# A change to a kernel

A Trainium2 kernel in raw Bass. Each change is traced through the code before it is run; then its result is given, and at the end why.

## The inputs

From the reference program:

~~~python
kernel_name = 'mk_sandwich_d1_jaxref_r8_4d51bd'
~~~

The reference program's inputs, by name, type and shape:

~~~text
L0_attn_x: float32 [4, 512, 128]
L0_attn_Wq: float32 [128, 128]
L0_attn_Wk: float32 [128, 128]
L0_attn_Wv: float32 [128, 128]
L0_attn_Wo: float32 [128, 128]
L0_ffn_w_ln1: float32 [128]
L0_ffn_Wq: float32 [128, 1024]
L0_ffn_Wkva: float32 [128, 48]
L0_ffn_Wkvb: float32 [16, 512]
L0_ffn_Wo: float32 [1024, 128]
L0_ffn_w_ln2: float32 [128]
L0_ffn_Wgate: float32 [128, 8]
L0_ffn_expert_bias: float32 [8]
L0_ffn_Wg: float32 [8, 128, 64]
L0_ffn_Wu: float32 [8, 128, 64]
L0_ffn_Wd: float32 [8, 64, 128]
L0_ffn_sWg: float32 [1, 128, 64]
L0_ffn_sWu: float32 [1, 128, 64]
L0_ffn_sWd: float32 [1, 64, 128]
~~~

## The kernel

This version passes the check below. Parts that the changes do not touch are left out, as marked.

~~~python
from contextlib import ExitStack
import concourse.bass as bass
from concourse import mybir
F32 = mybir.dt.float32
F32R = mybir.dt.float32r
BF16 = mybir.dt.bfloat16
ALU = mybir.AluOpType
ACT = mybir.ActivationFunctionType
AX = mybir.AxisListType
P = 128
B, T, C = 4, 512, 128
NT = T // P
H = 16
G, HG = 4, 4
D1 = C // H
NOPE, ROPE, LAT = 32, 32, 16
D2 = NOPE + ROPE
DK2 = LAT + ROPE
E, I = 8, 64
EPS = 1e-5
# ... lines 21 to 25 left out
UNITS = 10
# ... lines 27 to 36 left out
NG = G * len(PHASES)
LAYER = [PHASES[n // G][0] for n in range(NG)]
SEQ = [PHASES[n // G][1] for n in range(NG)]
# ... lines 40 to 42 left out
def beside():
# ... lines 44 to 46 left out
    def row(b, *stages):
        out = []
        for (n, h), name, part in stages:
            out.append((n, h, name, b, part))
            if name in ("o1y", "lnb", "route"):
                out.append((*divmod(HG * n + h + 1, HG), name + "2", b, part))
        return out
# ... lines 54 to 61 left out
    plan = [(n - 1, int(n > 0), "turnmax", n, 0) for n in range(NG)]
# ... lines 63 to 84 left out
    plan += row(1, ((9, 1), "o1T", 0), ((9, 3), "o1y", 0), ((10, 2), "lna", 0), ((11, 0), "lna2", 0), ((11, 2), "lnb", 0),
                ((12, 0), "x2T", 0), ((12, 1), "kst", 0), ((12, 1), "latv", 0), ((12, 2), "qabs", 0),
                ((12, 3), "qabs", 1), ((12, 3), "kst2", 0), ((13, 0), "ropeA", 0), ((13, 0), "ropeA", 1), ((13, 1), "ropeB", 0), ((13, 2), "ropeB", 1),
                ((13, 2), "ropeA", 2), ((13, 2), "ropeA", 3), ((13, 3), "ropeB", 2), ((14, 0), "ropeB", 3), ((16, 3), "load2", 0), ((17, 0), "load2", 1),
                ((17, 1), "load2", 2), ((17, 2), "load2", 3))
    plan += row(2, ((13, 0), "o1T", 0), ((13, 1), "o1y", 0), ((14, 0), "lna", 0), ((14, 2), "lna2", 0), ((15, 0), "lnb", 0),
                ((15, 2), "x2T", 0), ((15, 3), "qabs", 0), ((16, 0), "qabs", 1), ((16, 1), "kst", 0),
                ((16, 2), "latv", 0), ((16, 2), "kst2", 0), ((17, 0), "ropeA", 0), ((17, 0), "ropeA", 1), ((17, 1), "ropeB", 0), ((17, 2), "ropeB", 1),
                ((17, 2), "ropeA", 2), ((17, 2), "ropeA", 3), ((17, 3), "ropeB", 2), ((18, 0), "ropeB", 3), ((21, 0), "load2", 0), ((22, 0), "load2", 1),
                ((23, 0), "load2", 2), ((24, 0), "load2", 3))
    plan += row(0, ((20, 0), "experts_in", 0))
    plan += row(0, ((18, 1), "o2T", 0), ((18, 2), "o2y", 0), ((19, 0), "rms2", 0), ((20, 1), "x3T", 0), ((20, 2), "logit", 0),
                ((20, 3), "route", 0), ((20, 3), "shared", 0), ((21, 1), "pairA", 0), ((21, 3), "combT", 0),
                ((22, 0), "pairB", 0), ((22, 2), "pairA", 1), ((22, 3), "pairB", 1), ((23, 1), "pairA", 2),
                ((23, 2), "pairB", 2), ((24, 3), "pairA", 3), ((25, 0), "pairB", 3), ((25, 1), "y3", 0), ((25, 3), "fin", 0))
    plan += row(3, ((21, 0), "o1T", 0), ((21, 1), "o1y", 0), ((21, 3), "lna", 0), ((22, 1), "lna2", 0), ((22, 3), "lnb", 0),
                ((23, 0), "x2T", 0), ((23, 1), "qabs", 0), ((23, 2), "qabs", 1), ((23, 2), "ropeA", 0), ((23, 2), "ropeA", 1), ((23, 3), "ropeB", 0), ((24, 0), "ropeB", 1),
                ((24, 0), "ropeA", 2), ((24, 0), "ropeA", 3), ((24, 1), "ropeB", 2),
                ((24, 1), "kst", 0), ((24, 2), "latv", 0), ((24, 2), "kst2", 0), ((24, 3), "ropeB", 3), ((25, 0), "load2", 0), ((26, 0), "load2", 1),
                ((27, 0), "load2", 2), ((28, 0), "load2", 3))
# ... lines 105 to 116 stand in the diff
TAKES = {"turnmax": (1, 0, 0, 0), "x1T": (1, 0, 0, 0), "q1": (2, 0, 1, 0), "k1": (0, 0, 1, 0), "v1": (1, 0, 0, 0), "wprod": (2, 0, 0, 0),
         "wturn": (1, 0, 0, 0), "ln1": (0, 1, 0, 0), "ln1n": (0, 0, 0, 1), "o1T": (1, 0, 0, 0), "o1y": (1, 0, 0, 0), "o1y2": (0, 1, 0, 0),
         "lna2": (0, 1, 0, 0), "lnb": (0, 0, 0, 1), "x2T": (1, 0, 0, 0), "kst": (2, 0, 1, 0),
         "latv": (1, 0, 0, 0), "qabs": (1, 0, 0, 0), "ropeA": (2, 0, 1, 0), "ropeA2": (0, 0, 1, 0), "o2T": (2, 0, 0, 0), "o2y": (1, 1, 0, 0),
         "rms2": (0, 0, 0, 1), "x3T": (1, 0, 0, 0), "logit": (1, 0, 0, 0), "combT": (1, 0, 0, 0), "shared": (1, 0, 0, 0),
         "pairA": (2, 0, 0, 0), "pairB": (1, 0, 0, 0), "y3": (1, 1, 0, 0)}
BANK0, NORM0, JOB0, TILE0, TURN_OF = {}, {}, {}, {}, []
_n = [0, 0, 0, 0]
for _, _, _stage, _b, _part in BESIDE:
    BANK0[_stage, _b, _part], NORM0[_stage, _b], JOB0[_stage, _b, _part], TILE0[_stage, _b] = _n
    if _stage in ("x1T", "x2T", "x3T"):
        TURN_OF.append(_n[0])
    _takes = "ropeA2" if _stage == "ropeA" and _part % 2 else _stage
    _n = [a + t for a, t in zip(_n, TAKES.get(_takes, (0, 0, 0, 0)))]
# ... lines 131 to 137 stand in the diff
GATED_BEFORE, _u = {}, None
for _, _, _stage, _b, _part in BESIDE:
    if _stage in ("shared", "pairA"):
        GATED_BEFORE[_stage, _b, _part] = _u
        _u = BANK0[_stage, _b, _part] + TAKES[_stage][0] - 1
QTILE = {}
for _, _, _stage, _b, _part in BESIDE:
    if _stage in ("qabs", "ropeB"):
        QTILE[_stage, _b, _part] = len(QTILE)
SCALE_OF, TURN_ORDER, _k = {}, {}, 0
for _, _, _stage, _b, _ in BESIDE:
    if _stage in ("ln1", "o1y2", "lna2", "o2y", "y3"):
        _k += 1
        SCALE_OF[{"ln1": "ln1n", "o1y2": "lna", "lna2": "lnb", "o2y": "rms2", "y3": "fin"}[_stage], _b] = _k
        _k += _stage == "lna2"
    if _stage in ("ln1n", "lnb", "rms2"):
        TURN_ORDER[_stage, _b] = len(TURN_ORDER)
ONT_AFTER, _k = {}, 0
for _, _, _stage, _b, _ in BESIDE:
# ... lines 157 to 159 left out
def block_program(nc, x, wqkv, wo1, wkva, wq_nope, wq_rope, wkvb, wo2, ln1w, ln2w, wgate, gbias, wgu, wgu_s, wd,
                  wd_s, ident, masks, rope1, ropek, ropeq, rank, expert_rows, out):
    with ExitStack() as ctx:
        def sb(name, shape, dt=F32):
            return ctx.enter_context(nc.sbuf_tensor(name, shape, dt))
        def sem(name):
            return ctx.enter_context(nc.semaphore(name))
# ... lines 167 to 187 left out
        xs = [sb(f"x{b}", [P, NT, C]) for b in range(B)]
        xn = sb("xn", [P, NT, C])
        y_b = sb("y_b", [P, NT, C])
        stats = sb("stats", [P, NT, 6])
        mv = [sb(f"mv{k}", [P, NT, 2]) for k in range(4)]
        ve = [sb(f"ve{k}", [P, NT]) for k in range(4)]
        rstd = [sb(f"rstd{k}", [P, NT]) for k in range(4)]
        nmean = [sb(f"nmean{k}", [P, NT]) if k != 2 else None for k in range(4)]
        sq = sb("sq", [P, NT])
        rstd_xn, nmean_xn = sb("rstd_xn", [P, NT]), sb("nmean_xn", [P, NT])
        sums = sb("sums", [P, NT])
# ... lines 199 to 210 left out
        NM = sb("NM", [P, NT, H])
# ... lines 212 to 216 left out
        OT = sb("OT", [P, T])
# ... lines 218 to 233 left out
        y_c = k_flat[:, 0:T].rearrange("p (t c) -> p t c", t=NT)
# ... lines 235 to 246 left out
        hres = [sb("hres0", [P, NT, C])[:], room1[:, 3 * T:4 * T].rearrange("p (t c) -> p t c", t=NT),
# ... lines 248 to 251 left out
        ps = ctx.enter_context(nc.psum_tensor("ps", [P, 8, T], F32))
        ST0, BK_O = 2, 5
        loaded_first, loaded_qkv, loaded, x_loaded = sem("loaded_first"), sem("loaded_qkv"), sem("loaded"), sem("x_loaded")
        x0_loaded, x1_loaded, wuv_ready = sem("x0_loaded"), sem("x1_loaded"), sem("wuv_ready")
        loaded_rope, ones_ready, zeros_ready = sem("loaded_rope"), sem("ones_ready"), sem("zeros_ready")
        loaded_late = sem("loaded_late")
        consts_ready, cleared = sem("consts_ready"), sem("cleared")
        dve_step, pool_step = sem("dve_step"), sem("pool_step")
        score_fill, fill_read = sem("score_fill"), sem("fill_read")
        rec_ready = sem("rec_ready")
        m_step, m_copied = sem("m_step"), sem("m_copied")
        m_stacked = [sem(f"m_stacked{g}") for g in range(G)]
        st_ready, exp_done = sem("st_ready"), sem("exp_done")
        causal = sem("causal")
        pv, ot_ready, o_turned, on_ready = sem("pv"), sem("ot_ready"), sem("o_turned"), sem("on_ready")
        bank_full = sem("bank_full")
        bank_read = [sem(f"bank_read{k}") for k in range(8)]
        y_normed, yc_normed, hres_ready, scale_ready = sem("y_normed"), sem("yc_normed"), sem("hres_ready"), sem("scale_ready")
        var_ready, xn_ready, x1_ready = sem("var_ready"), sem("xn_ready"), sem("x1_ready")
        xT1_ready, xT2_ready, xT3_ready = sem("xT1_ready"), sem("xT2_ready"), sem("xT3_ready")
        terms_ready, whole_ready = sem("terms_ready"), [sem("whole_ready0"), sem("whole_ready1")]
        job_done = [sem("job_done0"), sem("job_done1")]
        high1, middle1, rest1, low1 = ([sem(f"{name}{k}") for k in range(2)] for name in ("high1", "middle1", "rest1", "low1"))
        blocks_zero = sem("blocks_zero")
        stored1 = sem("stored1")
        stack1_late, loaded_blocks, queries_zero = sem("stack1_late"), sem("loaded_blocks"), sem("queries_zero")
        loaded_erow = sem("loaded_erow")
        stack1_in = [sem(f"stack1_in{g}") for g in range(G)]
        vc_ready, v1_ready, v2_ready = sem("vc_ready"), sem("v1_ready"), sem("v2_ready")
        k_high, k_low = sem("k_high"), sem("k_low")
        ont_ready, y_ready = sem("ont_ready"), sem("y_ready")
        q_high, q_low = sem("q_high"), sem("q_low")
        q_stored = [sem("q_stored0"), sem("q_stored1")]
        stack2_in = [sem(f"stack2_in{g}") for g in range(G)]
        gate_in, gate_exp, comb_ready, ct_high, ct_low = (sem("gate_in"), sem("gate_exp"), sem("comb_ready"),
# ... lines 287 to 292 stand in the diff
        LOADS = ((wo1_sb[:], wo1[:]), (ln1w_sb[:], ln1w[:]), (wkva_sb[:], wkva[:]), (wqr_sb[:], wq_rope[:, 0]),
                 (ropek_sb[:], ropek[:]), (ropeq_sb[0:P // 2], odd_rows), (ropeq_sb[P // 2:P], odd_rows), (ln2w_sb[:], ln2w[:]),
                 (wgate_sb[:], wgate[:]), (gbias_sb[:], gbias[:]), (rank_sb[:], rank[:]))
        BLOCK_LOADS = []
        for h in range(HG):
# ... lines 298 to 305 left out
        def was_read(u):
            return bank_read[BANK[u]], USE[u] + 1
# ... lines 308 to 319 left out
        def _(sp):
            x_seq = x.rearrange("(b n p) c -> b p n c", b=B, p=P)
            out_seq = out.rearrange("(b n p) c -> b p n c", b=B, p=P)
            sp.dma_start(xs[0][:], x_seq[0]).then_inc(x0_loaded, 16)
            for dst, src in FIRST_LOADS:
                sp.dma_start(dst, src).then_inc(loaded_first, 16)
            sp.dma_start(wqkv_sb[:], wqkv[:, 0:5:2]).then_inc(loaded_qkv, 16)
            sp.dma_start(xs[1][:], x_seq[1]).then_inc(x1_loaded, 16)
            for dst, src in ROPE_LOADS:
                sp.dma_start(dst, src).then_inc(loaded_rope, 16)
            def load_erow(b, _):
                sp.dma_start(erow_sb, expert_rows[:]).then_inc(loaded_erow, 16)
            def rest(b, _):
                for k in range(2, B):
                    sp.dma_start(xs[k][:], x_seq[k]).then_inc(x_loaded, 16)
                for dst, src in LOADS:
                    sp.dma_start(dst, src).then_inc(loaded, 16)
            def turnmax(m, _):
                g = m % G
                sp.wait_ge(m_copied, m + 1)
# ... lines 340 to 351 left out
            def load1(b, g):
                sp.wait_ge(stored1, STORED1 * (b + 1))
                if b == 0:
                    sp.wait_ge(consts_ready, STACK_ZEROS)
                    sp.wait_ge(cleared, QUERY_ZEROS)
                else:
                    sp.wait_ge(st_ready, UNITS * (first_group(1, b - 1) + g + 1))
                if b == g == 0:
                    for lo, arrived in ((0, stack1_in[0]), (2, stack1_late)):
                        rows = [[2 * H * T, 3 * D1], [0, 3], [1, 2 * T]]
                        sp.dma_start(QS1[0:72, lo:lo + 2, :], bass.AP(scr_1, lo * T, rows)).then_inc(arrived, 16)
                    return
                heads = slice(HG * g, HG * g + HG)
                first = 10 * b * P + HG * g
                rows = [[2 * H * T, 3 * D1], [0, 3], [1, HG * T]]
                sp.dma_start(QS1[0:72, heads, :], bass.AP(scr_1, first * T, rows)).then_inc(stack1_in[g], 16)
                rows = [[2 * H * T, 3 * D1], [2 * P * T, 3], [1, HG * T]]
                sp.dma_start(KS1[0:72, heads, :], bass.AP(scr_1, (first + H) * T, rows)).then_inc(stack1_in[g], 16)
            def store2(stage):
                def _(b, part):
                    c = QTILE[stage, b, part]
                    sp.wait_ge(q_low, c + 1)
# ... lines 374 to 377 left out
            def load2(b, g):
                pair = 2 * (g // 2)
                tiles = [QTILE["qabs", b, 0], QTILE["qabs", b, 1], QTILE["ropeB", b, pair], QTILE["ropeB", b, pair + 1]]
                for k in range(2):
                    sp.wait_ge(q_stored[k], 16 * max([c // 2 + 1 for c in tiles if c % 2 == k] + [1]))
                if b == 0:
                    sp.wait_ge(cleared, LAYER2)
                    sp.wait_ge(queries_zero, G)
                else:
                    sp.wait_ge(st_ready, UNITS * (first_group(2, b - 1) + g + 1))
                heads = slice(HG * g, HG * g + HG)
                for a in range(2):
                    for t in range(2):
                        sp.dma_start(QS2[DK2 * a + 8 * t:DK2 * a + 8 * t + 8, heads, :].bitcast(F32),
                                     scr_2[b, t, a].rearrange("(r h) t -> r h t", h=H)[:, heads, :])\
                          .then_inc(stack2_in[g], 16)
                    for odd in range(2):
                        rows = scr_2[b, 2 + pair + odd, a, 64 * (g % 2):64 * (g % 2) + 64]
                        sp.dma_start(QS2[DK2 * a + LAT + odd:DK2 * a + DK2:2, heads, :].bitcast(F32),
                                     rows.rearrange("(h i) t -> i h t", h=HG)).then_inc(stack2_in[g], 16)
            def experts_in(b, _):
                sp.wait_ge(st_ready, UNITS * (first_group(1, B - 1) + G))
# ... lines 400 to 410 stand in the diff
                zeros = OT[:].bitcast(BF16)
                for _ in range(count):
                    pe.matmul(ps[:, BK_O, :], zeros[:, 0:P], zeros[:, 0:T], start=True, stop=True)
            def warm(k, _):
                if k == 0:
                    pe.wait_ge(zeros_ready, 1)
                keep_busy((24, 4, 4, 10, 12)[k])
            def products(dst, n, h, i, k, first, alone):
                if LAYER[n] == 1:
                    return pe.matmul(dst, QS1[0:MROW, h, P * i:P * i + P], KS1[0:MROW, h, 0:P * k], start=first, stop=alone,
                                     skip_group_check=not alone)
                return pe.matmul(dst, QS2[0:MROW, h, P * i:P * i + P], K1[0:MROW, SEQ[n] % 2, 0:P * k], start=first,
                                 stop=alone, skip_group_check=not alone)
            def fills_of(hh):
                return 2 * hh + hh // 2, 2 + hh % 2 + hh // 3
            def scores_for_max(n, hh, i):
# ... lines 427 to 432 left out
                for j in range(heads):
                    mm = products(bank[:, w * j:w * j + w], n, h - heads + 1 + j, 3 - i, 4 - i, j == 0, heads == 1)
                if heads > 1:
                    last = bank.rearrange("p (a k) -> p a k", a=heads)[:, :, w - P:w]
                    mm = pe.matmul(last, identb[:], below[:, 3 * P:T].unsqueeze(1).to_broadcast([P, heads, P]), start=False,
                                   stop=True, skip_group_check=True)
                mm.then_inc(score_fill, 1)
# ... lines 440 to 444 left out
            def scores_t2(bank, n, j, i):
                heads = slice(HG * (n % G), HG * (n % G) + HG)
                for keys in (K1, K2):
                    mm = pe.matmul(bank.rearrange("p (h q) -> p h q", h=HG), keys[:, SEQ[n] % 2, P * j:P * j + P],
                                   QS2[:, heads, P * i:P * i + P], start=(keys is K1), stop=(keys is K2))
                return mm
            def scores_for_exp(n, hh, i):
# ... lines 452 to 462 left out
                if LAYER[n] == 2:
                    mm = scores_t2(bank, n, *BLOCKS2[u % UNITS])
                else:
                    tiles = (((0, T, h, 0),), ((0, 3 * P, h, 1), (3 * P, T, h, 3)),
                             ((0, 256, h - 1, 2), (256, T, h, 2)))[i]
                    for lo, hi, head, j in tiles:
                        mm = scores_t1(bank[:, lo:hi], head, j)
                mm.then_inc(st_ready, 1)
            def values(n, j):
# ... lines 472 to 478 left out
                for hh in range(HG):
# ... lines 480 to 490 left out
                    mm = pe.matmul(out, v, p, start=(j == 0), stop=(j == NT - 1), skip_group_check=True)
                if j == NT - 1:
                    mm.then_inc(pv, 1)
            def turn_out(n):
                pe.wait_ge(ot_ready, n + 1)
                for t in range(NT):
                    mm = pe.transpose(ps[:, BK_O, P * t:P * t + P], OT[:, P * t:P * t + P], ident_sb[:])
                mm.then_inc(o_turned, 1)
            def main(n, hh):
                if hh == 0 and n + 2 < NG:
                    m = n + 2
                    if m == 0:
                        pe.wait_ge(consts_ready, CONSTS)
                        for k in range(2):
                            pe.wait_ge(bank_read[k], PRE_BANKS.count(k))
# ... lines 506 to 521 left out
            def bank(u):
                if USE[u]:
                    pe.wait_ge(bank_read[BANK[u]], USE[u])
                return ps[:, bank_of(u), :]
            def turnmax(n, _):
                pe.wait_ge(m_step, MSTEPS[n + 1])
                dst = bank(BANK0["turnmax", n, 0])
                for t in range(NT):
                    if LAYER[n] == 1:
                        mm = pe.transpose(dst[0:3 * HG, :].bitcast(BF16)[:, P * t:P * t + P],
                                          MB[:, t, :, :].rearrange("p a h -> p (a h)"), identb[:])
                    else:
                        mm = pe.transpose(dst[0:2 * HG, P * t:P * t + P],
                                          MF[:, t, :, :].bitcast(F32).rearrange("p a h -> p (a h)"), ident_sb[:])
                mm.then_inc(bank_full, 1)
            def turn_tile(stage):
                def _(b, part):
                    u = BANK0[stage, b, part]
                    if u == 0:
                        pe.wait_ge(loaded_first, ALL_FIRST)
# ... lines 542 to 547 stand in the diff
            def project(u, w, xT, rows=P):
                pe.matmul(bank(u)[0:rows, :], w, xT, start=True, stop=True).then_inc(bank_full, 1)
            def q1(b, _):
                if b == 0:
                    pe.wait_ge(wuv_ready, 2)
# ... lines 553 to 555 left out
            def v1(b, _):
# ... lines 557 to 559 left out
                for t in range(NT):
                    mm = pe.matmul(dst[:, P * t:P * t + P], xT1[:, P * t:P * t + P], wqkv_sb[:, 2, :], start=True, stop=True)
                mm.then_inc(bank_full, 1)
            def wprod(b, _):
                u = BANK0["wprod", 0, 0]
                pe.wait_ge(loaded_blocks, ALL_BLOCKS)
                for k, w in enumerate((wqn_sb, wo2_sb)):
                    dst = bank(u + k)
                    for g in range(G):
                        mm = pe.matmul(dst[:, 0:H * LAT].rearrange("c (h g r) -> c g h r", h=HG, g=G)[:, g], w[:, g, :],
                                       wkvb_sb[:, g], start=True, stop=True)
                    mm.then_inc(bank_full, 1)
            def wturn(b, _):
# ... lines 573 to 575 left out
                for a in range(2):
                    mm = pe.transpose(dst[:, P * a:P * a + P], wco_t[:, a, :], ident_sb[:])
                mm.then_inc(bank_full, 1)
            def o1T(b, _):
# ... lines 580 to 583 left out
                for t in range(NT):
                    mm = pe.transpose(dst[:, P * t:P * t + P], ON1[:, t, :], ident_sb[:])
                mm.then_inc(bank_full, 1)
            def outputs(stage, ready, weights):
                def _(b, part):
                    pe.wait_ge(ont_ready, ready(b))
                    dst = bank(BANK0[stage, b, 0])
                    for t in range(NT):
# ... lines 592 to 597 stand in the diff
                pe.wait_ge(xT2_ready, b + 1)
                for k in range(2):
                    project(BANK0["kst", b, 0] + k, wkva_sb[:, k, :], xT2[:])
            def latv(b, _):
                pe.wait_ge(xT2_ready, b + 1)
                dst = bank(BANK0["latv", b, 0])
                for t in range(NT):
                    mm = pe.matmul(dst[:, LAT * t:LAT * t + LAT], xT2[:, P * t:P * t + P], wkva_sb[:, 0, 0:LAT], start=True,
                                   stop=True)
                mm.then_inc(bank_full, 1)
# ... lines 608 to 610 left out
            def ropeA(b, part):
# ... lines 612 to 617 left out
            def o2T(b, _):
                pe.wait_ge(on_ready, first_group(2, b) + G)
                for a in range(2):
                    dst = bank(BANK0["o2T", b, 0] + a)
                    for t in range(NT):
                        mm = pe.transpose(dst[:, P * t:P * t + P], ON2[:, t, P * a:P * a + P], ident_sb[:])
                    mm.then_inc(bank_full, 1)
            def logit(b, _):
                pe.wait_ge(xT3_ready, b + 1)
                dst = bank(BANK0["logit", b, 0])
                for t in range(NT):
                    mm = pe.matmul(dst[:, E * t:E * t + E], xT3[:, P * t:P * t + P], wgate_sb[:], start=True, stop=True)
                mm.then_inc(bank_full, 1)
            def shared(b, _):
                pe.wait_ge(loaded_late, 16 * len(LATE_LOADS))
                project(BANK0["shared", b, 0], wgus_sb, xT3)
            def pairA(b, part):
                for k in range(2):
                    project(BANK0["pairA", b, part] + k, wgu_sb[:, part, k, :], xT3)
            def combT(b, _):
                pe.wait_ge(comb_ready, b + 1)
                dst = bank(BANK0["combT", b, 0])
                for t in range(NT):
                    mm = pe.transpose(dst[0:E, P * t:P * t + P], comb[:, t, :], ident_sb[:])
                mm.then_inc(bank_full, 1)
            def pairB(b, part):
# ... lines 644 to 650 stand in the diff
                    y3part(b, part)
            def y3part(b, part):
                pe.wait_ge(h_ready, 5 * b + part + 1)
                dst = ps[:, BANK[BANK0["y3", b, 0]], :]
                for t in range(NT):
                    h, w = (HH[0:I, 4, P * t:P * t + P], wds_sb) if part == 0 else (HH[:, part - 1, P * t:P * t + P],
# ... lines 657 to 662 stand in the diff
                y3part=y3part, turnmax=turnmax, x1T=turn_tile("x1T"), warm=warm, q1=q1, v1=v1, wprod=wprod, wturn=wturn, o1T=o1T,
                o1y=outputs("o1y", lambda b: ONT_AFTER["o1T", b], [wo1_sb[:]]), x2T=turn_tile("x2T"), kst=kst, latv=latv,
                qabs=qabs, ropeA=ropeA, o2T=o2T,
                o2y=outputs("o2y", lambda b: ONT_AFTER["o2T", b], [wco_sb[:, 0, :], wco_sb[:, 1, :]]),
                x3T=turn_tile("x3T"), logit=logit, shared=shared, pairA=pairA, combT=combT, pairB=pairB, y3=y3))
        @block.scalar
        def _(act):
            act.wait_ge(blocks_zero, 1)
            for dst, src in BLOCK_LOADS:
                act.dma_start(dst, src).then_inc(loaded_blocks, 16)
            def main(n, hh):
# ... lines 674 to 684 left out
                if hh == 2 and 1 <= n <= NG:
# ... lines 686 to 688 left out
                    act.activation(OT[:], ps[:, BK_O, :], ACT.Copy).then_inc(ot_ready, 1)
            def full(u):
                act.wait_ge(bank_full, u + 1)
                return ps[:, bank_of(u), :]
            def turnmax(m, _):
                if m >= 2:
                    act.wait_ge(m_stacked[(m - 2) % G], 16 * ((m - 2) // G + 1))
                src = full(BANK0["turnmax", m, 0])
# ... lines 697 to 699 left out
                else:
                    act.activation(MP[0:2 * HG, m % 2, :], src[0:2 * HG, :], ACT.Copy).then_inc(m_copied, 1)
                act.wait_ge(m_copied, m + 1)
                act.sem_inc(bank_read[bank_of(BANK0["turnmax", m, 0])], 1)
            def take(stage, dst, ready, scale=1.0):
                def _(b, part):
                    src = full(BANK0[stage, b, part])
                    act.activation(dst, src, ACT.Copy, scale=scale).then_inc(ready, 1)
                    act.wait_ge(ready, b + 1)
# ... lines 709 to 722 left out
            def v1a(b, _):
                src = full(BANK0["v1", b, 0])
# ... lines 725 to 746 left out
            def turned(stage):
                def _(b, part):
                    for a in range(TAKES[stage][0]):
                        u = BANK0[stage, b, 0] + a
                        src = full(u)
                        act.activation(ONT[:, a, :], src, ACT.Copy).then_inc(ont_ready, 1)
                        act.wait_ge(ont_ready, ONT_AFTER[stage, b] - TAKES[stage][0] + a + 1)
                        act.sem_inc(bank_read[bank_of(u)], 1)
# ... lines 755 to 763 left out
            def latv(b, _):
                src = full(BANK0["latv", b, 0])
# ... lines 766 to 772 left out
                act.sem_inc(bank_read[bank_of(BANK0["latv", b, 0])], 1)
# ... lines 774 to 776 left out
            def qabs(b, part):
                c = QTILE["qabs", b, part]
                src = full(BANK0["qabs", b, part])
                slot_sent(c)
                act.activation(QC[:, c % 2, 0, :], src, ACT.Copy).then_inc(q_high, 1)
            def ropeB(b, part):
                c, j = QTILE["ropeB", b, part], JOB0["ropeA", b, part]
# ... lines 784 to 786 left out
            def logit(b, _):
                act.wait_ge(gate_in, b + 1)
                act.activation(probs, key, ACT.Exp).then_inc(gate_exp, 1)
            def o1y(b, _):
                u = BANK0["o1y", b, 0]
                src = full(u)
                if b:
                    act.wait_ge(x1_ready, b)
# ... lines 795 to 802 stand in the diff
            def tile_free(stage, b):
                j = TILE0[stage, b]
                if j:
                    act.wait_ge(bank_full, TURN_OF[j - 1] + 1)
            def ln1n(b, _):
                if b == 0:
                    return
                act.wait_ge(scale_ready, SCALE_OF["ln1n", b])
                tile_free("ln1n", b)
                affine(xn, xs[b], rstd[0], nmean[0]).then_inc(xn_ready, 1)
            def lna(b, _):
                act.wait_ge(scale_ready, SCALE_OF["lna", b])
                affine(y_b, y_b, rstd[1], nmean[1]).then_inc(y_normed, 1)
            def lnb(b, _):
                act.wait_ge(scale_ready, SCALE_OF["lnb", b] + 1)
                tile_free("lnb", b)
                affine(xn, xs[b], rstd_xn, nmean_xn).then_inc(xn_ready, 1)
            def lnb2(b, _):
                if b == 2:
                    act.wait_ge(stored1, STORED1 * B)
                affine(hres[b], xs[b], rstd[1], nmean[1]).then_inc(hres_ready, 1)
# ... lines 824 to 833 stand in the diff
            def tanh(stage):
                def _(b, part):
                    k = 5 * b + (0 if stage == "shared" else part + 1)
                    rows = I if stage == "shared" else P
                    src = full(BANK0[stage, b, part])
                    if k >= 2:
                        act.wait_ge(gated, k - 1)
                    act.activation(sg[0:rows, k % 2, :], src[0:rows, :], ACT.Tanh, scale=0.5).then_inc(tanh_ready, 1)
                return _
            stream(main, dict(
                turnmax=turnmax, x1T=take("x1T", xT1, xT1_ready), v1=v1, v1a=v1a, load1=load1, ones=ones, parts1=parts1, parts1b=parts1b,
                o1T=turned("o1T"), o1y=o1y, ln1n=ln1n, lna=lna, lnb=lnb, lnb2=lnb2, rms2=rms2, fin=fin,
                x2T=take("x2T", xT2[:], xT2_ready, ln1w_sb[:]), kst2=kst2, latv=latv, qabs=qabs, ropeB=ropeB,
                o2T=turned("o2T"), x3T=take("x3T", xT3, xT3_ready, ln2w_sb[:]), logit=logit, combT=combT,
                shared=tanh("shared"), pairA=tanh("pairA")))
        @block.gpsimd
        def _(pool):
            steps = [0]
            def step(ins):
                steps[0] += 1
                ins.then_inc(pool_step, 1)
                pool.wait_ge(pool_step, steps[0])
            def power(chain):
# ... lines 857 to 862 stand in the diff
                        pool.sem_inc(scale_ready, 1)
                    else:
                        pool.tensor_tensor(nmean[chain][:], nmean[chain][:], rstd[chain][:], ALU.mult)\
                            .then_inc(scale_ready, 1)
                return _
            def lna(b, _):
                pool.wait_ge(y_normed, b + 1)
                pool.tensor_tensor(xs[b][:], xs[b][:], y_b[:], ALU.add).then_inc(x1_ready, 1)
            def lna2(b, _):
                scale("lna2", 1)(b, 0)
                k = SCALE_OF["lnb", b]
                pool.wait_ge(scale_ready, k)
                step(pool.tensor_tensor(sq[:], mv[1][:, :, 1], rstd[1][:], ALU.mult))
                step(pool.tensor_tensor(sq[:], sq[:], rstd[1][:], ALU.mult))
                step(pool.tensor_scalar(sq[:], sq[:], EPS, None, ALU.add))
                step(pool.tensor_tensor(sq[:], sq[:], half[:], ALU.pow))
                if b:
                    pool.wait_ge(xn_ready, TURN_ORDER["lnb", b - 1] + 1)
# ... lines 881 to 886 stand in the diff
                ins.then_inc(cleared, 1)
                pool.wait_ge(cleared, count)
            def clear2(_, part):
                n = V1_ONES
                clear(pool.memset(V2[:], 1.0), n + 1)
# ... lines 892 to 911 left out
            def parts1b(b, _):
                for k, stage in enumerate(("q1", "k1")):
# ... lines 914 to 919 left out
                    pool.sem_inc(job_done[j], 1)
# ... lines 921 to 957 left out
            stream(main, dict(
                clear2=clear2, ln1=scale("ln1", 0), q1=join_terms("q1", [ALU.add]), k1=join_terms("k1", [ALU.subtract]), parts1=parts1, parts1b=parts1b, v1c=v1c,
                o1y2=scale("o1y2", 1), lna=lna, lna2=lna2, kst=join_terms("kst", [ALU.add]),
                ropeA=join_terms("ropeA", [ALU.subtract, ALU.add]), ropeB=ropeB,
                o2y=scale("o2y", 2), y3=scale("y3", 3), fin=fin))
        @block.vector
        def _(dve):
            steps = [0]
            def step(ins):
                steps[0] += 1
                ins.then_inc(dve_step, 1)
                dve.wait_ge(dve_step, steps[0])
            def moments(src, chain):
                for t in range(NT):
                    last = dve.bn_stats(stats[:, t, :], src[:, t, :])
                step(last)
                for t in range(NT):
                    last = dve.bn_aggr(mv[chain][:, t, :], stats[:, t, :])
                step(last)
            def layer_var(chain):
                dve.tensor_scalar(nmean[chain][:], mv[chain][:, :, 0], -1.0, None, ALU.mult)
                dve.tensor_scalar(ve[chain][:], mv[chain][:, :, 1], EPS, None, ALU.add).then_inc(var_ready, 1)
            def full(u):
                dve.wait_ge(bank_full, u + 1)
                return ps[:, bank_of(u), :]
# ... lines 983 to 985 left out
            def maximum(n, hh, i):
# ... lines 987 to 996 left out
                src, dst = ((bank, NM[:, 3, h:h + 1]), (bank[:, 0:3 * P], NM[:, 2, h:h + 1]),
# ... lines 998 to 1066 left out
            def rotation(stage, table):
                def _(b, part):
# ... lines 1069 to 1071 left out
                    for k in range(2):
                        src = full(u + k)
                        last = dve.tensor_tensor(terms[:, j % 2, k, :], src, table[:, k, :], ALU.mult)
# ... lines 1075 to 1078 left out
            def rotation_of_pair(u, j, second, table):
                if j >= 2:
                    dve.wait_ge(job_done[j % 2], j // 2)
                for k in range(2):
                    bank = u + (1 - k if second else k)
                    last = dve.tensor_tensor(terms[:, j % 2, k, :], full(bank), table[:, k, :], ALU.mult)
# ... lines 1085 to 1113 left out
            def ln1n(b, _):
                if b == 0:
                    dve.wait_ge(scale_ready, SCALE_OF["ln1n", 0])
                    for t in range(NT):
                        last = dve.tensor_scalar(xn[:, t, :], xs[0][:, t, :], rstd[0][:, t:t + 1], nmean[0][:, t:t + 1],
                                                 ALU.mult, ALU.add)
                    last.then_inc(xn_ready, 1)
            def ropeA(b, part):
                rotation_of_pair(BANK0["ropeA", b, part - part % 2], JOB0["ropeA", b, part], part % 2 == 1, ropeq_sb)
            def wprod(b, _):
                u = BANK0["wprod", 0, 0]
                dve.tensor_copy(wabs_sb[:].rearrange("p a b -> p (a b)").rearrange("p (r h) -> p r h", h=H),
                                full(u)[:, 0:H * LAT].rearrange("p (h r) -> p r h", h=H)).then_inc(bank_read[bank_of(u)], 1)
                dve.tensor_copy(wco_t.rearrange("p a b -> p (a b)"), full(u + 1)[:, 0:H * LAT])\
                   .then_inc(bank_read[bank_of(u + 1)], 1)
# ... lines 1129 to 1131 left out
            def wturn(b, _):
                u = BANK0["wturn", 0, 0]
                dve.tensor_copy(wco_sb[:].rearrange("p a b -> p (a b)"), full(u)[:, 0:2 * P]).then_inc(bank_read[bank_of(u)], 1)
                dve.wait_ge(*was_read(u))
                dve.sem_inc(consts_ready, 1)
# ... lines 1137 to 1144 left out
            def lna2(b, _):
                dve.wait_ge(x1_ready, b + 1)
                moments(xs[b], 1)
                layer_var(1)
            def kst2(b, _):
# ... lines 1150 to 1154 left out
                dve.sem_inc(job_done[j % 2], 1)
            def qabs(b, part):
                u, c = BANK0["qabs", b, part], QTILE["qabs", b, part]
                dve.wait_ge(q_high, c + 1)
                if c:
                    dve.wait_ge(q_low, c)
                dve.tensor_tensor(QC[:, c % 2, 1, :], full(u), QC[:, c % 2, 0, :].bitcast(F32), ALU.subtract)\
# ... lines 1162 to 1170 stand in the diff
                moments(hres[b], 2)
                step(dve.tensor_tensor(sums[:], mv[2][:, :, 0], mv[2][:, :, 0], ALU.mult))
                dve.scalar_tensor_tensor(out=ve[2][:], in0=sums[:], scalar=EPS, in1=mv[2][:, :, 1], op0=ALU.add,
                                         op1=ALU.add).then_inc(var_ready, 1)
            def wide(v):
                return v.unsqueeze(2).to_broadcast([P, NT, E])
            def logit(b, _):
                u = BANK0["logit", b, 0]
                dve.tensor_tensor(lg, full(u)[:, 0:NT * E].rearrange("p (t e) -> p t e", t=NT),
                                  gbias_sb[:].unsqueeze(1).to_broadcast([P, NT, E]), ALU.add).then_inc(bank_read[bank_of(u)], 1)
                dve.wait_ge(*was_read(u))
                step(dve.tensor_reduce(mx, lg, AX.X, ALU.max))
                dve.tensor_tensor(key, lg, wide(mx), ALU.subtract).then_inc(gate_in, 1)
            def choose(prob, chosen):
                step(dve.tensor_reduce(mx, prob, AX.X, ALU.max))
                step(dve.tensor_tensor(eq, prob, wide(mx), ALU.is_ge))
# ... lines 1187 to 1189 left out
            def route(b, _):
# ... lines 1191 to 1193 left out
            def route2(b, _):
# ... lines 1195 to 1199 left out
                dve.tensor_tensor(comb, s2, wide(sums[:]), ALU.mult).then_inc(comb_ready, 1)
            def combT(b, _):
# ... lines 1202 to 1206 left out
                dve.sem_inc(bank_read[bank_of(u)], 1)
            def gate(stage):
                def _(b, part):
                    u = BANK0[stage, b, part]
                    k = 5 * b + (0 if stage == "shared" else part + 1)
                    rows, row = (I, 4) if stage == "shared" else (P, part)
# ... lines 1213 to 1216 left out
                    dve.scalar_tensor_tensor(out=gs[up, :], in0=sg[0:rows, k % 2, :], scalar=1.0,
                                             in1=full(u)[0:rows, :], op0=ALU.add, op1=ALU.mult).then_inc(gated, 1)
                    dve.wait_ge(gated, k + 1)
                    v = u
                    if stage != "shared":
                        dve.sem_inc(bank_read[bank_of(u)], 1)
                        v = u + 1
                    dve.scalar_tensor_tensor(out=HH[0:rows, row, :], in0=gs[up, :], scalar=0.5, in1=full(v)[up, :],
                                             op0=ALU.mult, op1=ALU.mult).then_inc(bank_read[bank_of(v)], 1)
                    if stage == "shared":
                        dve.wait_ge(*was_read(v))
                        dve.sem_inc(h_ready, 1)
                return _
            def pairB(b, part):
                u = BANK0["pairB", b, part]
                v = BANK0["pairA", b, part] + 1
                dve.wait_ge(*was_read(v))
                dve.tensor_tensor(HH[:, part, :], HH[:, part, :], full(u), ALU.mult).then_inc(h_ready, 1)
                dve.wait_ge(h_ready, 5 * b + part + 2)
                dve.sem_inc(bank_read[bank_of(u)], 1)
            def y3(b, _):
# ... lines 1238 to 1243 stand in the diff
                moments(y_c, 3)
                layer_var(3)
            dve.memset(wkvb_sb.rearrange("p g h r -> p (g h r)"), 0.0).then_inc(blocks_zero, 1)
            dve.memset(OT[:, 0:T // 2], 0.0).then_inc(zeros_ready, 1)
            dve.memset(two_ones[:], TWO_ONES).then_inc(zeros_ready, 1)
            dve.memset(KS1[64:MROW].bitcast(F32), 0.0).then_inc(consts_ready, 1)
# ... lines 1250 to 1256 stand in the diff
    k_above_q = np.triu(np.full((P, P), NEG, np.float32), 1)
    masks = np.stack([k_above_q, k_above_q.T], axis=1)
    t = np.arange(T, dtype=np.float32)[:, None]
    def table(freqs):
        ang = (t * freqs[None, :].astype(np.float32)).astype(np.float32).astype(np.float64)
# ... lines 1262 to 1315 left out
~~~

## The check

Each version is built for the chip and then run in the instruction-level simulator with its race detector on. The run must end, and the outputs must be finite and agree with the reference within bounds. A version can fail by a data race, a semaphore race, a deadlock, NaN or inf, wrong values, a read of memory that it has not written, or a refusal by the build. The simulator fills memory that was never written with NaN and refuses most reads of bytes that still belong to an earlier tile.

## Change 1, to the kernel above

~~~diff
--- before.py
+++ after.py
@@ -105,12 +105,13 @@
     plan += experts(1, 25, False)
     two = experts(2, 29, True)
     plan += [e for e in two if e[2] not in ("y3", "fin")]
-    plan += row(3, ((33, 1), "o2T", 0), ((33, 1), "o2y", 0)) + row(2, ((33, 1), "y3", 0))
-    plan += row(3, ((33, 1), "rms2", 0), ((33, 1), "x3T", 0), ((33, 1), "logit", 0)) + row(2, ((33, 1), "fin", 0))
-    plan += [(33, 2, name, 3, part) for name, part in (
-        ("route", 0), ("shared", 0), ("route2", 0), ("pairA", 0), ("pairA", 1), ("combT", 0), ("pairA", 2), ("y3part", 0),
-        ("pairB", 0), ("y3part", 1), ("pairB", 1), ("pairA", 3), ("y3part", 2), ("pairB", 2), ("y3part", 3), ("pairB", 3),
-        ("y3part", 4), ("y3", 0), ("fin", 0))]
+    plan += [(33, 1, name, b, part) for name, b, part in (
+        ("y3part", 2, 0), ("o2T", 3, 0), ("y3part", 2, 1), ("o2y", 3, 0), ("y3part", 2, 2), ("y3part", 2, 3), ("y3part", 2, 4),
+        ("y3", 2, 0), ("rms2", 3, 0), ("x3T", 3, 0), ("logit", 3, 0))]
+    plan += [(33, 2, name, b, part) for name, b, part in (
+        ("route", 3, 0), ("route2", 3, 0), ("shared", 3, 0), ("pairA", 3, 0), ("pairA", 3, 1), ("combT", 3, 0), ("fin", 2, 0),
+        ("pairA", 3, 2), ("pairB", 3, 0), ("pairA", 3, 3), ("pairB", 3, 1), ("y3part", 3, 0), ("pairB", 3, 2), ("y3part", 3, 1),
+        ("pairB", 3, 3), ("y3part", 3, 2), ("y3part", 3, 3), ("y3part", 3, 4), ("y3", 3, 0), ("fin", 3, 0))]
     return sorted(plan, key=lambda e: (e[0], e[1]))
 BESIDE = beside()
 LAST = max(e[0] for e in BESIDE)
@@ -131,7 +132,7 @@
 BANK, PRE_BANKS = [], (6, 7, 0, 1, 2, 3, 4, 6, 7, 1)
 for _u in range(_n[0]):
     _k = _u - BANK0["o2T", B - 1, 0]
-    BANK.append(PRE_BANKS[_u] if _u < len(PRE_BANKS) else 4 if _u == BANK0["y3", B - 1, 0] else 6 + _u % 2 if _k < 0 else (6, 7, 0, 1, 2, 3)[_k % 6])
+    BANK.append(PRE_BANKS[_u] if _u < len(PRE_BANKS) else 4 if _u == BANK0["y3", B - 1, 0] else 6 + _u % 2 if _k < 0 else (6, 7, 0, 1, 2, 3, 5)[_k % 7])
 USE = [BANK[:_u].count(BANK[_u]) for _u in range(_n[0])]
 def bank_of(u):
     return BANK[u]
@@ -287,6 +288,8 @@
                                                           sem("ct_high"), sem("ct_low"))
         tanh_ready, gated, h_ready = sem("tanh_ready"), sem("gated"), sem("h_ready")
         out_ready, out_sent = sem("out_ready"), sem("out_sent")
+        last_y, last_added, last_xn = sem("last_y"), sem("last_added"), sem("last_xn")
+        last_y3, last_half, last_out = sem("last_y3"), sem("last_half"), [sem("last_out0"), sem("last_out1")]
         odd_rows = ropeq.rearrange("(r two) k t -> r two k t", two=2)[:, 1]
         FIRST_LOADS = ((ident_sb[:], ident[:]), (masks_sb, masks[:]))
         ROPE_LOADS = [(rope1_sb[2 * H * d + H * s:2 * H * d + H * s + H], rope1[H * d:H * d + H]) for d in range(D1 // 2) for s in range(2)]
@@ -400,11 +403,16 @@
                 for dst, src in LATE_LOADS:
                     sp.dma_start(dst, src).then_inc(loaded_late, 16)
             def fin(b, _):
+                if b == B - 1:
+                    for lo in (2, 0):
+                        sp.wait_ge(last_out[lo // 2], 1)
+                        sp.dma_start(out_seq[b][:, lo:lo + 2], xs[b][:, lo:lo + 2, :]).then_inc(out_sent, 16)
+                    return
                 sp.wait_ge(out_ready, b + 1)
                 sp.dma_start(out_seq[b], xs[b][:]).then_inc(out_sent, 16)
             stream(lambda n, hh: None, dict(turnmax=turnmax, load_erow=load_erow, rest=rest, store1=store1, load1=load1, qabs=store2("qabs"), ropeB=store2("ropeB"),
                               load2=load2, experts_in=experts_in, fin=fin))
-            sp.wait_ge(out_sent, 16 * B)
+            sp.wait_ge(out_sent, 16 * (B + 1))
         @block.tensor
         def _(pe):
             def keep_busy(count):
@@ -542,6 +550,8 @@
                     pe.wait_ge(xn_ready, TURN_OF.index(u) + 1)
                     dst = bank(u)
                     for t in range(NT):
+                        if (stage, b, t) == ("x3T", B - 1, 2):
+                            pe.wait_ge(last_xn, 1)
                         mm = pe.transpose(dst[:, P * t:P * t + P], xn[:, t, :], ident_sb[:])
                     mm.then_inc(bank_full, 1)
                 return _
@@ -592,6 +602,8 @@
                         for a, w in enumerate(weights):
                             mm = pe.matmul(dst[:, P * t:P * t + P], ONT[:, a, P * t:P * t + P], w, start=(a == 0),
                                            stop=(a == len(weights) - 1))
+                        if (stage, b, t) == ("o2y", B - 1, 1):
+                            mm.then_inc(last_y, 1)
                     mm.then_inc(bank_full, 1)
                 return _
             def kst(b, _):
@@ -644,7 +656,7 @@
                 pe.wait_ge(ct_low, b + 1)
                 project(BANK0["pairB", b, part], erow[:, part, :], CT)
             def y3(b, _):
-                if b == B - 1:
+                if b >= B - 2:
                     return
                 bank(BANK0["y3", b, 0])
                 for part in range(5):
@@ -657,6 +669,8 @@
                                                                                    wd_sb[:, part - 1, :])
                     mm = pe.matmul(dst[:, P * t:P * t + P], h, w, start=(part == 0 and t == 0), stop=(part == 4),
                                    skip_group_check=True)
+                    if (b, part, t) == (B - 1, 4, 1):
+                        mm.then_inc(last_y3, 1)
                 if part == 4:
                     mm.then_inc(bank_full, 1)
             stream(main, dict(
@@ -795,8 +809,8 @@
                 act.activation(y_b[:].rearrange("p t c -> p (t c)"), src, ACT.Copy).then_inc(y_ready, 1)
                 act.wait_ge(y_ready, b + 1)
                 act.sem_inc(bank_read[bank_of(u)], 1)
-            def affine(dst, src, scales, adds):
-                for t in range(NT):
+            def affine(dst, src, scales, adds, tiles=range(NT)):
+                for t in tiles:
                     last = act.activation(dst[:, t, :], src[:, t, :], ACT.Identity, scale=scales[:, t:t + 1],
                                           bias=adds[:, t:t + 1] if adds else 0.0)
                 return last
@@ -824,10 +838,10 @@
             def rms2(b, _):
                 act.wait_ge(scale_ready, SCALE_OF["rms2", b])
                 tile_free("rms2", b)
-                affine(xn, hres[b], rstd[2], None).then_inc(xn_ready, 1)
+                affine(xn, hres[b], rstd[2], None, range(2) if b == B - 1 else range(NT)).then_inc(xn_ready, 1)
             def fin(b, _):
                 act.wait_ge(scale_ready, SCALE_OF["fin", b])
-                affine(y_c, y_c, rstd[3], nmean[3]).then_inc(yc_normed, 1)
+                affine(y_c, y_c, rstd[3], nmean[3], range(2) if b == B - 1 else range(NT)).then_inc(yc_normed, 1)
             def combT(b, _):
                 src = full(BANK0["combT", b, 0])
                 act.activation(CT[0:E, :], src[0:E, :], ACT.Copy).then_inc(ct_high, 1)
@@ -857,6 +871,8 @@
                 step(pool.tensor_tensor(rstd[chain][:], ve[chain][:], half[:], ALU.pow))
             def scale(stage, chain):
                 def _(b, part):
+                    if b == B - 1 and stage in ("o2y", "y3"):
+                        return
                     pool.wait_ge(var_ready, NORM0[stage, b] + 1)
                     power(chain)
                     if stage == "o2y":
@@ -881,6 +897,8 @@
                 pool.tensor_tensor(rstd_xn[:], rstd[1][:], sq[:], ALU.mult)
                 pool.tensor_tensor(nmean_xn[:], nmean[1][:], sq[:], ALU.mult).then_inc(scale_ready, 1)
             def fin(b, _):
+                if b == B - 1:
+                    return
                 pool.wait_ge(yc_normed, b + 1)
                 pool.tensor_tensor(xs[b][:], xs[b][:], y_c, ALU.add).then_inc(out_ready, 1)
             def clear(ins, count):
@@ -1162,9 +1180,53 @@
                    .then_inc(q_low, 1)
                 dve.wait_ge(q_low, c + 1)
                 dve.sem_inc(bank_read[bank_of(u)], 1)
+            def last_sum(dst, first, u, ready, k):
+                y = ps[:, bank_of(u), :].rearrange("p (t c) -> p t c", t=NT)
+                for t in (0, 2):
+                    if t == 0:
+                        dve.wait_ge(ready, 1)
+                    else:
+                        full(u)
+                    dve.tensor_tensor(dst[:, t:t + 2, :], first[:, t:t + 2, :], y[:, t:t + 2, :], ALU.add).then_inc(last_added, 1)
+                    dve.wait_ge(last_added, 2 * k + t // 2 + 1)
+                    for s in (t, t + 1):
+                        last = dve.bn_stats(stats[:, s, :], dst[:, s, :])
+                step(last)
+            def last_power(chain):
+                step(dve.tensor_scalar(ve[chain][:], ve[chain][:], EPS, None, ALU.add))
+                step(dve.tensor_scalar(rstd[chain][:], ve[chain][:], -0.5, None, ALU.mult))
+            def rms2(b, _):
+                if b == B - 1:
+                    dve.wait_ge(bank_full, TURN_OF[TILE0["rms2", b] - 1] + 1)
+                    for t in range(2, NT):
+                        last = dve.tensor_scalar(xn[:, t, :], hres[b][:, t, :], rstd[2][:, t:t + 1], None, ALU.mult)
+                    last.then_inc(last_xn, 1)
+            def fin(b, _):
+                if b == B - 1:
+                    for t in range(2, NT):
+                        last = dve.scalar_tensor_tensor(out=y_c[:, t, :], in0=y_c[:, t, :], scalar=rstd[3][:, t:t + 1],
+                                                        in1=xs[b][:, t, :], op0=ALU.mult, op1=ALU.add)
+                    last.then_inc(last_half, 1)
+                    dve.wait_ge(last_half, 1)
+                    for t in range(2, NT):
+                        last = dve.tensor_scalar(xs[b][:, t, :], y_c[:, t, :], nmean[3][:, t:t + 1], None, ALU.add)
+                    last.then_inc(last_out[1], 1)
+                    dve.wait_ge(yc_normed, b + 1)
+                    dve.tensor_tensor(xs[b][:, 0:2, :], xs[b][:, 0:2, :], y_c[:, 0:2, :], ALU.add).then_inc(last_out[0], 1)
             def o2y(b, _):
                 u = BANK0["o2y", b, 0]
                 dve.wait_ge(hres_ready, b + 1)
+                if b == B - 1:
+                    last_sum(hres[b], hres[b], u, last_y, 0)
+                    dve.sem_inc(bank_read[bank_of(u)], 1)
+                    for t in range(NT):
+                        last = dve.bn_aggr(mv[2][:, t, :], stats[:, t, :])
+                    step(last)
+                    step(dve.tensor_tensor(sums[:], mv[2][:, :, 0], mv[2][:, :, 0], ALU.mult))
+                    step(dve.tensor_tensor(ve[2][:], sums[:], mv[2][:, :, 1], ALU.add))
+                    last_power(2)
+                    dve.sem_inc(scale_ready, 1)
+                    return
                 dve.tensor_tensor(hres[b], hres[b], full(u).rearrange("p (t c) -> p t c", t=NT), ALU.add)\
                    .then_inc(bank_read[bank_of(u)], 1)
                 dve.wait_ge(*was_read(u))
@@ -1238,6 +1300,17 @@
                 u = BANK0["y3", b, 0]
                 if b:
                     dve.wait_ge(out_ready, b)
+                if b == B - 1:
+                    last_sum(y_c, hres[b], u, last_y3, 1)
+                    for t in range(NT):
+                        last = dve.bn_aggr(mv[3][:, t, :], stats[:, t, :])
+                    step(last)
+                    step(dve.tensor_copy(ve[3][:], mv[3][:, :, 1]))
+                    last_power(3)
+                    step(dve.scalar_tensor_tensor(out=nmean[3][:], in0=mv[3][:, :, 0], scalar=-1.0, in1=rstd[3][:],
+                                                  op0=ALU.mult, op1=ALU.mult))
+                    dve.sem_inc(scale_ready, 1)
+                    return
                 dve.tensor_tensor(y_c, hres[b], full(u).rearrange("p (t c) -> p t c", t=NT), ALU.add)\
                    .then_inc(bank_read[bank_of(u)], 1)
                 dve.wait_ge(*was_read(u))
@@ -1250,7 +1323,7 @@
             stream(main, dict(
                 ln1=ln1, ln1n=ln1n, parts1=parts1, parts1b=parts1b, consts=consts, consts2=consts2, erow=erow_in, q1=q1, k1=k1, wprod=wprod, wturn=wturn,
                 o1y2=o1y2, lna2=lna2, kst=rotation("kst", ropek_sb), kst2=kst2, qabs=qabs,
-                ropeA=ropeA, o2y=o2y, logit=logit, route=route, route2=route2, combT=combT,
+                ropeA=ropeA, o2y=o2y, rms2=rms2, fin=fin, logit=logit, route=route, route2=route2, combT=combT,
                 shared=gate("shared"), pairA=gate("pairA"), pairB=pairB, y3=y3))
 def _constants(np):
     ident = np.eye(P, dtype=np.float32)
~~~

### Trace

1. Hunks, in order.
 - Plan tail: sequence 2's `y3part` 0–4 are interleaved with `o2T`/`o2y` of sequence 3 at (33, 1). `fin` 2 moves into (33, 2).
 - `BANK`: the tail ring goes from 6 banks to 7, adding bank 5.
 - New semaphores `last_y`, `last_added`, `last_xn`, `last_y3`, `last_half`, `last_out`.
 - SP `fin` for b=3: two half stores, final wait `16 * (B + 1)`.
 - PE: `x3T` waits `last_xn` at t=2; `o2y` raises `last_y` at t=1; `y3` returns for b≥2; `y3part` raises `last_y3`.
 - ACT: `affine` gets `tiles`; `rms2` and `fin` do two tiles for b=3.
 - Pool: `scale` returns for b=3 in `o2y` and `y3`; `fin` returns for b=3.
 - DVE: `last_sum`, `last_power`, `rms2`, `fin`, and new b=3 branches in `o2y` and `y3`.

2. Tail banks. With _k counted from `o2T` 3: `o2T` takes 6, 7; `o2y` 0; `y3` 2 takes 1 (_k=3); `x3T` 2; `logit` 3; `shared` 5 (_k=6); `pairA` 0 takes 6, 7; `pairA` 1 takes 0, 1; `combT` 2; `pairA` 2 takes 3, 5; `pairB` 0 takes 6; `pairA` 3 takes 7, 0; `pairB` 1–3 take 1, 2, 3; `y3` 3 takes 4. Is bank 5 free at `shared` 3, where `USE` is 0 and `bank` waits for nothing? Its other user is `turn_out`. PE has passed `pe.wait_ge(on_ready, first_group(2, b) + G)` in `o2T` 3, so the turned output of the last group has been consumed.

3. Does `y3part(2, 0)` write bank 1 unguarded, now that `bank(BANK0["y3", b, 0])` is skipped for b=2? The prior counted uses of bank 1 are the two in `PRE_BANKS`, and PE already waited `bank_read[k], PRE_BANKS.count(k)` in `main`. Bank 1's later score fills are read by DVE before `m_step` can reach the value that `turnmax` waits for on PE; the fill lines themselves are left out. No failure is shown here.

4. `bank_full` order. PE raises it for `o2T` (two), `o2y`, then at `y3part(2, 4)`. The plan's numbering is `o2T`, `o2y`, `y3` 2, so the uses agree with the counts. `start=(part == 0 and t == 0)` clears bank 1 only, and the matmuls in between go to banks 6, 7 and 0.

5. `scale_ready` now has two incrementers, Pool and DVE. Could DVE's increment at `o2y` 3 satisfy ACT's wait in `fin` 1? DVE reaches it only after `last_y`, which comes after PE's wait on `ont_ready`, raised by ACT's `turned("o2T")` for b=3. That ACT instruction follows `fin` 1 on ACT's in-order stream, given the plan (the expert rows of sequence 1 are left out, but their base is 25). The order therefore holds through ACT.

6. DVE `o2y` 3. `last_sum` waits `last_y` ≥ 1 for columns 0:256 of bank 0, and `full(u)` for the rest. The two halves wait `last_added` 1 and 2. PE may still be writing bank 0 for t=2, 3 while DVE reads t=0, 1 of the same bank: the Trainium skill's PSUM page says a TensorE write beside a VectorE read of one bank × quadrant raises a collision, whatever columns are touched. That is a real chip hazard of this hunk: `last_y` orders the bytes of t=0, 1 but not the bank against t=2, 3. Whether the simulator's detector counts by bank or by bytes is not printed.

7. `last_power`: `rstd` is `ve * -0.5` with `ALU.mult`. Pool's `power` computes `ALU.pow` with `half`. With ve = 1, pow at exponent -0.5 would give 1 and this gives -0.5. So `rstd[2]` and `rstd[3]` are wrong for sequence 3, and its output is finite and wrong, if the program reaches the end.

8. Does every `var_ready` wait still get its count? Pool's `scale` waits `var_ready, NORM0[stage, b] + 1`. `NORM0` sums the second entry of `TAKES`: 1 each for `ln1`, `o1y2`, `lna2`, `o2y`, `y3`. The diff does not alter `TAKES`, so `"o2y": (1, 1, 0, 0)` still counts for b=3.

9. Count at `y3` 2. The sort is stable and all entries at (33, 1) keep their order, with ("o2y", 3, 0) before ("y3", 2, 0). Before `y3` 2 come 4 `ln1`, 4 `o1y2`, 4 `lna2`, 4 `o2y` and 2 `y3`, so `NORM0["y3", 2]` = 18 and Pool waits for 19.

10. Increments. `layer_var` gives one per `ln1`, `o1y2`, `lna2` and `y3`; `o2y` gives one on its `scalar_tensor_tensor`. DVE's `o2y` for b=3 now runs `last_sum`, the `bn_aggr` steps, `last_power(2)`, `dve.sem_inc(scale_ready, 1)` and `return`: no `var_ready`. The total after `y3` 2 is 4+4+4+3+3 = 18. The `ln1` and `o1y2` bodies are left out; an extra increment there would have released the earlier waits of the passing code too soon, so one each is the consistent reading.

11. Can a later increment bring 19? The only remaining norm is `y3` 3. Its branch also ends with `sem_inc(scale_ready)` and `return`, without `layer_var`. Pool thus stays at `y3` 2 for ever.

12. What hangs on it? ACT `fin` 2 waits `scale_ready` at `SCALE_OF["fin", 2]`, one above the `rms2` 3 value, which needs Pool's increment. `yc_normed` stays at 2, Pool's `fin` 2 never raises `out_ready` to 3, and DVE's `y3` 3 waits `out_ready, b` = 3. SP's `fin` 2 waits `out_ready` 3 as well. DVE's own `scale_ready` increment for `y3` 3 lies behind that wait, so it cannot stand in.

13. Remaining places. `x3T` 3 at t=2 waits `last_xn`, raised by DVE `rms2` after `y3` 2, which needs only `out_ready` 2 and `bank_full`; no cycle there. SP's 16·5 is three whole stores plus two halves.

14. Ranking. The missing `var_ready` increment is certain on every schedule and stops the run before outputs can be compared, so the wrong power of step 7 would not be seen first. The bank overlap of step 6 depends on timing and on how the detector counts. The forecast is a deadlock at Pool's `y3` 2 wait.

Verdict before the run: it deadlocks (chance of passing: 2 in 100).

### Result

The version failed with a data race.

~~~text
PsumBankConflict: PSUM bank conflict (core 0): DVE READ(ps) and the earlier PE WRITE(ps) both use PSUM bank 0, partitions 0-31, and nothing orders them: the earlier instruction is PE instruction #2361 and engine DVE is only synchronized with PE instructions through #2357.
Prior Instruction I-4128 :  PE Matmult out=[dt.float32@ps_set+384:[[4096, 128], [1, 128]]] in=[dt.float32@wco_sb_set+128:[[256, 128], [1, 128]], dt.float32@ONT_set+896:[[1024, 128], [1, 128]]] start_tensor_calc=False stop_tensor_calc=True tile_size=(128, 128) tile_position=(0, 0)  update:S[bank_full]++1
Current Instruction I-8062 : DVE TensorTensor wait:S[last_y]>=1 out=[dt.float32@KS1_set+512:[[4096, 128], [1, 256]]] in=[dt.float32@KS1_set+512:[[4096, 128], [1, 256]], dt.float32@ps_set:[[4096, 128], [1, 256]]] op=AluOpType.add  update:S[last_added]++1
~~~

## Trying a fix

Step 6: `last_y` releases DVE (I-8062) after PE #2357, while #2361, raising `bank_full`, still writes bank 0. `last_y3` repeats this on bank 4. Both halves need `full(u)`. Hidden behind it: the missing `var_ready` increment (steps 8 to 12) and the `mult` power (step 7).

~~~diff
--- before.py
+++ after.py
@@ -289,6 +289,6 @@
         tanh_ready, gated, h_ready = sem("tanh_ready"), sem("gated"), sem("h_ready")
         out_ready, out_sent = sem("out_ready"), sem("out_sent")
-        last_y, last_added, last_xn = sem("last_y"), sem("last_added"), sem("last_xn")
-        last_y3, last_half, last_out = sem("last_y3"), sem("last_half"), [sem("last_out0"), sem("last_out1")]
+        last_added, last_xn = sem("last_added"), sem("last_xn")
+        last_half, last_out = sem("last_half"), [sem("last_out0"), sem("last_out1")]
         odd_rows = ropeq.rearrange("(r two) k t -> r two k t", two=2)[:, 1]
         FIRST_LOADS = ((ident_sb[:], ident[:]), (masks_sb, masks[:]))
@@ -603,6 +603,4 @@
                             mm = pe.matmul(dst[:, P * t:P * t + P], ONT[:, a, P * t:P * t + P], w, start=(a == 0),
                                            stop=(a == len(weights) - 1))
-                        if (stage, b, t) == ("o2y", B - 1, 1):
-                            mm.then_inc(last_y, 1)
                     mm.then_inc(bank_full, 1)
                 return _
@@ -670,6 +668,4 @@
                     mm = pe.matmul(dst[:, P * t:P * t + P], h, w, start=(part == 0 and t == 0), stop=(part == 4),
                                    skip_group_check=True)
-                    if (b, part, t) == (B - 1, 4, 1):
-                        mm.then_inc(last_y3, 1)
                 if part == 4:
                     mm.then_inc(bank_full, 1)
@@ -1181,11 +1177,7 @@
                 dve.wait_ge(q_low, c + 1)
                 dve.sem_inc(bank_read[bank_of(u)], 1)
-            def last_sum(dst, first, u, ready, k):
-                y = ps[:, bank_of(u), :].rearrange("p (t c) -> p t c", t=NT)
+            def last_sum(dst, first, u, k):
+                y = full(u).rearrange("p (t c) -> p t c", t=NT)
                 for t in (0, 2):
-                    if t == 0:
-                        dve.wait_ge(ready, 1)
-                    else:
-                        full(u)
                     dve.tensor_tensor(dst[:, t:t + 2, :], first[:, t:t + 2, :], y[:, t:t + 2, :], ALU.add).then_inc(last_added, 1)
                     dve.wait_ge(last_added, 2 * k + t // 2 + 1)
@@ -1195,5 +1187,5 @@
             def last_power(chain):
                 step(dve.tensor_scalar(ve[chain][:], ve[chain][:], EPS, None, ALU.add))
-                step(dve.tensor_scalar(rstd[chain][:], ve[chain][:], -0.5, None, ALU.mult))
+                step(dve.tensor_scalar(rstd[chain][:], ve[chain][:], -0.5, None, ALU.pow))
             def rms2(b, _):
                 if b == B - 1:
@@ -1218,5 +1210,5 @@
                 dve.wait_ge(hres_ready, b + 1)
                 if b == B - 1:
-                    last_sum(hres[b], hres[b], u, last_y, 0)
+                    last_sum(hres[b], hres[b], u, 0)
                     dve.sem_inc(bank_read[bank_of(u)], 1)
                     for t in range(NT):
@@ -1226,4 +1218,5 @@
                     step(dve.tensor_tensor(ve[2][:], sums[:], mv[2][:, :, 1], ALU.add))
                     last_power(2)
+                    dve.sem_inc(var_ready, 1)
                     dve.sem_inc(scale_ready, 1)
                     return
@@ -1302,5 +1295,5 @@
                     dve.wait_ge(out_ready, b)
                 if b == B - 1:
-                    last_sum(y_c, hres[b], u, last_y3, 1)
+                    last_sum(y_c, hres[b], u, 1)
                     for t in range(NT):
                         last = dve.bn_aggr(mv[3][:, t, :], stats[:, t, :])
~~~

`bank_full` at `u + 1` orders both DVE reads after the last write of banks 0 and 4. The added increment brings `var_ready` to 19 for Pool's `y3` 2, so `out_ready` can reach 3, and the power matches Pool's. The halves still split sums, normalising and stores. The risks are `ALU.pow` on DVE, used at no printed DVE line, and a left-out count in the new order; both look smaller than the chance of a pass. Chance of passing: 77 in 100.

The patched version was refused by the build.

~~~text
DOES NOT COMPILE: (TensorScalarPtr: I-8083)Source Kernel "kernel:"File "kernel.py",line 1189 [INTERNAL_ERROR] [NCC_IXCG864] ISA check failed
 6# 0x0000559B55F5A59B in bin/walrus_driver
[cut]
~~~

### A second try, on top of the first

The first try's patch fell short: the build refused it, so nothing was simulated and its other edits stand untested. The message, cut at its end, names a TensorScalarPtr, I-8083, at line 1189. Counting from the hunk header and less the four removed PE lines, line 1189 is the `rstd` line of `last_power`, the one edited to `ALU.pow`. VectorE's form of that instruction fails the ISA check, and `mult` gives the wrong value. Pool's `power` already builds and computes it. A repair can return the power of sequence 3 to Pool: drop the early return in `scale`, let DVE raise `var_ready` with `ve` finished, leave `scale_ready` to Pool, and make DVE's `rms2` and `fin` wait for it, since both read Pool's results.

~~~diff
--- before.py
+++ after.py
@@ -868,6 +868,4 @@
             def scale(stage, chain):
                 def _(b, part):
-                    if b == B - 1 and stage in ("o2y", "y3"):
-                        return
                     pool.wait_ge(var_ready, NORM0[stage, b] + 1)
                     power(chain)
@@ -1185,9 +1183,7 @@
                         last = dve.bn_stats(stats[:, s, :], dst[:, s, :])
                 step(last)
-            def last_power(chain):
-                step(dve.tensor_scalar(ve[chain][:], ve[chain][:], EPS, None, ALU.add))
-                step(dve.tensor_scalar(rstd[chain][:], ve[chain][:], -0.5, None, ALU.pow))
             def rms2(b, _):
                 if b == B - 1:
+                    dve.wait_ge(scale_ready, SCALE_OF["rms2", b])
                     dve.wait_ge(bank_full, TURN_OF[TILE0["rms2", b] - 1] + 1)
                     for t in range(2, NT):
@@ -1196,4 +1192,5 @@
             def fin(b, _):
                 if b == B - 1:
+                    dve.wait_ge(scale_ready, SCALE_OF["fin", b])
                     for t in range(2, NT):
                         last = dve.scalar_tensor_tensor(out=y_c[:, t, :], in0=y_c[:, t, :], scalar=rstd[3][:, t:t + 1],
@@ -1216,8 +1213,6 @@
                     step(last)
                     step(dve.tensor_tensor(sums[:], mv[2][:, :, 0], mv[2][:, :, 0], ALU.mult))
-                    step(dve.tensor_tensor(ve[2][:], sums[:], mv[2][:, :, 1], ALU.add))
-                    last_power(2)
-                    dve.sem_inc(var_ready, 1)
-                    dve.sem_inc(scale_ready, 1)
+                    dve.scalar_tensor_tensor(out=ve[2][:], in0=sums[:], scalar=EPS, in1=mv[2][:, :, 1], op0=ALU.add,
+                                             op1=ALU.add).then_inc(var_ready, 1)
                     return
                 dve.tensor_tensor(hres[b], hres[b], full(u).rearrange("p (t c) -> p t c", t=NT), ALU.add)\
@@ -1299,9 +1294,5 @@
                         last = dve.bn_aggr(mv[3][:, t, :], stats[:, t, :])
                     step(last)
-                    step(dve.tensor_copy(ve[3][:], mv[3][:, :, 1]))
-                    last_power(3)
-                    step(dve.scalar_tensor_tensor(out=nmean[3][:], in0=mv[3][:, :, 0], scalar=-1.0, in1=rstd[3][:],
-                                                  op0=ALU.mult, op1=ALU.mult))
-                    dve.sem_inc(scale_ready, 1)
+                    layer_var(3)
                     return
                 dve.tensor_tensor(y_c, hres[b], full(u).rearrange("p (t c) -> p t c", t=NT), ALU.add)\
~~~

Every instruction for the power now has a form that the passing kernel builds. Pool alone raises `scale_ready`, in the plan's order, and `var_ready` reaches 19 and 20 for its last two waits. DVE's new waits need Pool's `o2y` 3 and `y3` 3, which wait only for earlier DVE work, so no cycle shows. The remaining risk is the change's own reordering, never yet simulated past the bank conflict; it leaves a pass likely. Chance of passing: 83 in 100.

The patched version passed the check.

The run confirms the patched version as a whole, not each hunk alone; it was not run on a chip. The patch cures the conflict. It gives up the first half's overlap with the later matmuls, and DVE's own power. Try 2's "less the four removed PE lines" is short: the net four lines removed in `last_sum` count too, so 1197 becomes 1189. Try 1's power match and its count of 19 rest on left-out lines.

## Why change 1 failed

The Trainium skill's PSUM page gives the rule: two engines on one bank × quadrant at the same time collide, whichever columns they touch. Before the change DVE waited `full(u)`, raised after the bank's last matmul. Colliding accesses on a chip can end in `PSUM_COLLISION`, status 1004 and wrong data.

The first try met a second rule: an operation that one engine's instruction takes is not thereby legal in another instruction on another engine, and the build's ISA check decides. Pool's `power` is a `tensor_tensor` and the refused line a `tensor_scalar` on DVE; the message does not tell which difference counts.

The trace in hindsight. Step 6 reached the fault, and step 14 then ranked it second as one that "depends on timing and on how the detector counts". The check has its race detector on, and the page that step 6 cites counts by bank × quadrant, so missing order was enough. Position also decided it: DVE runs `o2y` 3 before `y3` 2, and nothing in it needs Pool's blocked `fin` 2, so the hang comes later. Calling the hang certain did not make it first.

Step 2 calls `turn_out` the other user of bank 5. That is incomplete: `keep_busy` writes `ps[:, BK_O, :]` too, and ACT copies that bank into `OT`. Its conclusion still holds, because `turn_out` waits for `ot_ready` from that copy and `keep_busy` is on PE's own queue.

Step 13, headed "Remaining places", stops at `x3T` and the store count, yet `last_y3` splits bank 4 in the same way. Step 1 lists that semaphore, and no step asked which bank the matmuls after it write.

The hang of steps 8 to 12 recounts correctly on one increment each for `ln1` and `o1y2` (18 against 19), but no run showed it alone. The patched version restores the increment and does not hang. Step 7's `ALU.mult` was not tested alone either, and the exponent in `half` is not printed. The patched version takes the power from Pool again.

To carry over. When a change signals a consumer part-way through a PSUM bank's matmuls, check whether the remaining matmuls write the same bank and quadrant, since disjoint columns do not help. Rank several faults by where each engine meets them in its stream.
